# A change to a kernel

A Trainium2 kernel in Tile for eight cores. Each change is traced through the code before it is run; then its result is given, and at the end why.

## The inputs

From the reference program:

~~~python
kernel_name = 'mk_adaln_ffn_d1_seqx_r8_42eab4'
~~~

The reference program's inputs, by name, type and shape, before any split over the cores:

~~~text
x: bfloat16 [64, 32, 512]
cond_128: bfloat16 [64, 128]
L0_cond_W0: bfloat16 [128, 128]
L0_cond_b0: bfloat16 [128]
L0_cond_W1: bfloat16 [128, 128]
L0_cond_b1: bfloat16 [128]
L0_cond_W2: bfloat16 [128, 8]
L0_cond_b2: bfloat16 [8]
L0_cond_weight: bfloat16 [8, 32, 32, 1]
L0_cond_bias_k: bfloat16 [8, 32]
L0_ffn_gate_w: bfloat16 [512, 8]
L0_ffn_up_w: bfloat16 [512, 1024]
L0_ffn_down_w: bfloat16 [1024, 512]
L0_ffn_fc1_w: bfloat16 [512, 256]
L0_ffn_fc2_w: bfloat16 [256, 512]
L0_ffn_expert_w: bfloat16 [256, 256]
L0_ffn_ln_gamma: bfloat16 [512]
L0_ffn_ln_beta: bfloat16 [512]
~~~

## The kernel

This version passes the check below.

~~~python
import concourse.bass as bass
import concourse.tile as tile
from concourse import mybir
from concourse.libnrt import (
    PhysicalAddress,
    get_dma_mask_from_physical,
    logical_to_physical_core_id,
)
BF = mybir.dt.bfloat16
F32 = mybir.dt.float32
ALU = mybir.AluOpType
ACTF = mybir.ActivationFunctionType
AX = mybir.AxisListType
EPS = 1e-5
ARMS = 256
def input_shard_spec() -> dict[str, tuple]:
    eight = ("core_a", "core_b", "hbm")
    return {"x": (eight, None, None), "cond_128": (eight, None)}
def _root(arm):
    lg = arm.logical - arm.logical % 8
    phys = logical_to_physical_core_id(lg, arm.node_id_4, trn_type="TRN2")
    mask = get_dma_mask_from_physical(int(arm) % 128, phys)
    return PhysicalAddress.from_phys(phys), mask
def kernel(tc: tile.TileContext, ins: dict, outs: list) -> None:
    nc = tc.nc
    out = outs[0]
    x, cond = ins["x"], ins["cond_128"]
    POOL, SP = mybir.EngineType.Pool, mybir.EngineType.SP
    with (
        tc.tile_pool(name="w", bufs=1) as wp,
        tc.tile_pool(name="s", bufs=1) as sp,
        tc.tile_pool(name="ps_sm", bufs=2, space=bass.MemoryType.PSUM) as ps_sm,
        tc.tile_pool(name="ps_x", bufs=2, space=bass.MemoryType.PSUM) as ps_x,
        tc.tile_pool(name="ps_u", bufs=2, space=bass.MemoryType.PSUM) as ps_u,
        tc.tile_pool(name="ps_z", bufs=2, space=bass.MemoryType.PSUM) as ps_z,
        nc.allow_non_contiguous_dma(reason="small transposed loads"),
    ):
        recv = [wp.tile([128, 8, 512], BF, name=f"recv{t}") for t in range(2)]
        outsb = [wp.tile([128, 512], BF, name=f"outsb{t}") for t in range(2)]
        condT = sp.tile([128, 8], BF, name="condT")
        w0 = sp.tile([128, 128], BF, name="w0")
        w1 = sp.tile([128, 128], BF, name="w1")
        w2 = sp.tile([128, 8], BF, name="w2")
        b0 = sp.tile([128, 1], BF, name="b0")
        b1 = sp.tile([128, 1], BF, name="b1")
        b2 = sp.tile([1, 8], BF, name="b2")
        wk = sp.tile([128, 2, 32], BF, name="wk")
        bk = sp.tile([1, 256], BF, name="bk")
        gw = sp.tile([128, 4, 8], BF, name="gw")
        x_sb = wp.tile([128, 2, 512], BF, name="x_sb")
        fc1 = wp.tile([128, 4, 256], BF, name="fc1")
        ew = wp.tile([128, 2, 256], BF, name="ew")
        fc2 = wp.tile([128, 2, 512], BF, name="fc2")
        up = [wp.tile([128, 4, 512], BF, name=f"up{i}") for i in range(2)]
        dn = [wp.tile([128, 4, 512], BF, name=f"dn{i}") for i in range(2)]
        gam = wp.tile([128, 512], BF, name="gam")
        bet = wp.tile([128, 512], BF, name="bet")
        nc.sync.dma_start(out=condT[:], in_=cond[:, :].rearrange("b d -> d b"))
        nc.scalar.dma_start(out=w0[:], in_=ins["L0_cond_W0"][:, :])
        nc.gpsimd.dma_start(out=b0[:], in_=ins["L0_cond_b0"][:].rearrange("(p o) -> p o", o=1))
        nc.sync.dma_start(out=w1[:], in_=ins["L0_cond_W1"][:, :])
        nc.scalar.dma_start(out=wk[:], in_=ins["L0_cond_weight"][:, :, :, :].rearrange("(c k) o i u -> (k o) c (i u)", c=2))
        nc.gpsimd.dma_start(out=b1[:], in_=ins["L0_cond_b1"][:].rearrange("(p o) -> p o", o=1))
        nc.sync.dma_start(out=x_sb[:], in_=x[:, :, :].rearrange("(g b) i h -> (b i) g h", g=2))
        nc.scalar.dma_start(out=w2[:], in_=ins["L0_cond_W2"][:, :])
        nc.gpsimd.dma_start(out=b2[:], in_=ins["L0_cond_b2"][:].rearrange("(o k) -> o k", o=1))
        nc.gpsimd.dma_start(out=bk[:], in_=ins["L0_cond_bias_k"][:, :].rearrange("(u k) o -> u (k o)", u=1))
        nc.gpsimd.dma_start(out=gw[:], in_=ins["L0_ffn_gate_w"][:, :].rearrange("(j p) e -> p j e", p=128))
        nc.sync.dma_start(out=ew[:], in_=ins["L0_ffn_expert_w"][:, :].rearrange("(j p) m -> p j m", p=128))
        nc.sync.dma_start(out=fc2[:], in_=ins["L0_ffn_fc2_w"][:, :].rearrange("(j p) m -> p j m", p=128))
        upv = ins["L0_ffn_up_w"][:, :].rearrange("(j p) m -> p j m", p=128)
        for i in range(2):
            nc.sync.dma_start(out=up[i][:], in_=upv[:, :, i * 512:(i + 1) * 512])
        nc.sync.dma_start(out=fc1[:], in_=ins["L0_ffn_fc1_w"][:, :].rearrange("(j p) m -> p j m", p=128))
        dnv = ins["L0_ffn_down_w"][:, :].rearrange("(i j p) m -> i p j m", p=128, i=2)
        for i in range(2):
            nc.sync.dma_start(out=dn[i][:], in_=dnv[i])
        nc.gpsimd.dma_start(out=gam[:], in_=ins["L0_ffn_ln_gamma"][:].partition_broadcast(128))
        nc.gpsimd.dma_start(out=bet[:], in_=ins["L0_ffn_ln_beta"][:].partition_broadcast(128))
        ident = sp.tile([128, 128], BF, name="ident")
        mask = sp.tile([128, 4], F32, name="mask")
        ones = sp.tile([128, 128], BF, name="ones")
        warm = sp.tile([128, 512], BF, name="warm")
        nc.vector.memset(warm[:], 0.0)
        nc.vector.memset(ones[:], 1.0 / 32.0)
        epst = sp.tile([128, 1], F32, name="epst")
        nc.vector.memset(epst[:], EPS)
        onerow = sp.tile([1, 128], BF, name="onerow")
        nc.vector.memset(onerow[:], 1.0)
        nc.vector.memset(ident[:], 1.0)
        nc.gpsimd.affine_select(out=ident[:], in_=ident[:], pattern=[[-1, 128]], compare_op=ALU.is_equal,
                                fill=0.0, base=0, channel_multiplier=1)
        nc.vector.memset(mask[:], 1.0)
        nc.gpsimd.affine_select(out=mask[:], in_=mask[:], pattern=[[-32, 4]], compare_op=ALU.is_ge,
                                fill=0.0, base=0, channel_multiplier=1)
        nc.gpsimd.affine_select(out=mask[:], in_=mask[:], pattern=[[32, 4]], compare_op=ALU.is_ge,
                                fill=0.0, base=31, channel_multiplier=-1)
        wz = ps_z.tile([128, 512], F32, name="z")
        for i in range(7):
            nc.tensor.matmul(wz[:], lhsT=warm[:, :128], rhs=warm[:], start=True, stop=True)
        h1p = ps_sm.tile([128, 8], F32, name="sm")
        nc.tensor.matmul(h1p[:], lhsT=w0[:], rhs=condT[:], start=True, stop=True)
        h1 = sp.tile([128, 8], BF, name="h1")
        nc.scalar.activation(out=h1[:], in_=h1p[:], func=ACTF.Gelu, bias=b0[:, 0:1])
        h2p = ps_sm.tile([128, 8], F32, name="sm")
        nc.tensor.matmul(h2p[:], lhsT=w1[:], rhs=h1[:], start=True, stop=True)
        h2 = sp.tile([128, 8, 32], BF, name="h2")
        nc.scalar.activation(out=h2[:], in_=h2p[:].unsqueeze(2).to_broadcast([128, 8, 32]), func=ACTF.Gelu,
                             bias=b1[:, 0:1])
        lg = ps_sm.tile([128, 2, 8], F32, name="sm")
        for g in range(2):
            nc.tensor.matmul(lg[:, g, :], lhsT=h2[:, 4 * g:4 * g + 4, :].rearrange("p b i -> p (b i)"), rhs=w2[:],
                             start=True, stop=False, skip_group_check=True)
            nc.tensor.matmul(lg[:, g, :], lhsT=onerow[:], rhs=b2[:], start=False, stop=True, skip_group_check=True)
        wkr = sp.tile([128, 2, 4, 32], BF, name="wkr")
        nc.vector.tensor_copy(out=wkr[:], in_=wk[:].unsqueeze(2).to_broadcast([128, 2, 4, 32]))
        wt4 = ps_sm.tile([128, 2, 8, 32], F32, name="sm")
        for c in range(2):
            nc.tensor.matmul(wt4[:, 0, 4 * c:4 * c + 4, :].rearrange("p k o -> p (k o)"),
                             lhsT=wkr[:, c].rearrange("p b i -> p (b i)"), rhs=ident[:],
                             start=True, stop=True, skip_group_check=True)
        nc.tensor.matmul(wt4[:, 1, :, :].rearrange("p k o -> p (k o)"), lhsT=onerow[:], rhs=bk[:],
                         start=True, stop=True, skip_group_check=True)
        mx = sp.tile([128, 2], F32, name="mx")
        nc.vector.tensor_reduce(out=mx[:], in_=lg[:], axis=AX.X, op=ALU.max)
        ls = sp.tile([128, 2, 8], F32, name="ls")
        nc.vector.tensor_tensor(out=ls[:], in0=lg[:], in1=mx[:].unsqueeze(2).to_broadcast([128, 2, 8]), op=ALU.subtract)
        es = sp.tile([128, 2, 8], F32, name="es")
        nc.scalar.activation(out=es[:], in_=ls[:], func=ACTF.Exp)
        sm = sp.tile([128, 2], F32, name="smx")
        nc.vector.tensor_reduce(out=sm[:], in_=es[:], axis=AX.X, op=ALU.add)
        rs = sp.tile([128, 2], F32, name="rs")
        nc.vector.reciprocal(out=rs[:], in_=sm[:])
        bd = [sp.tile([128, 2, 4, 32], BF, name=f"bd{w}") for w in range(2)]
        for w in range(2):
            pr = sp.tile([128, 2, 32, 8], F32, name=f"pr{w}")
            ag = sp.tile([128, 2, 32], F32, name=f"ag{w}")
            for g in range(2):
                nc.vector.tensor_tensor(out=pr[:, g].rearrange("p o k -> p k o"), in0=wt4[:, w],
                                        in1=es[:, g, :].unsqueeze(2).to_broadcast([128, 8, 32]), op=ALU.mult)
            nc.vector.tensor_reduce(out=ag[:], in_=pr[:], axis=AX.X, op=ALU.add)
            for g in range(2):
                nc.vector.scalar_tensor_tensor(
                    out=bd[w][:, g], in0=ag[:, g, :].unsqueeze(1).to_broadcast([128, 4, 32]), scalar=rs[:, g:g + 1],
                    in1=mask[:].unsqueeze(2).to_broadcast([128, 4, 32]), op0=ALU.mult, op1=ALU.mult)
        et = sp.tile([128, 2, 256], BF, name="et")
        etp = ps_u.tile([128, 2, 256], F32, name="u")
        for mj in range(2):
            for lj in range(2):
                nc.tensor.matmul(etp[:, mj, lj * 128:(lj + 1) * 128], lhsT=ew[:, lj, mj * 128:(mj + 1) * 128],
                                 rhs=ident[:], start=True, stop=True, skip_group_check=True)
        nc.scalar.copy(out=et[:], in_=etp[:])
        mm = wp.tile([128, 2, 512], BF, name="mm")
        for lj in range(2):
            mp = ps_u.tile([128, 512], F32, name="u")
            for mj in range(2):
                nc.tensor.matmul(mp[:], lhsT=et[:, mj, lj * 128:(lj + 1) * 128], rhs=fc2[:, mj, :],
                                 start=mj == 0, stop=mj == 1)
            nc.scalar.copy(out=mm[:, lj, :], in_=mp[:])
        xcT = wp.tile([128, 4, 256], BF, name="xcT")
        for jj in range(2):
            xp = ps_x.tile([128, 2, 256], F32, name="xp")
            for j2 in range(2):
                j = jj * 2 + j2
                for g in range(2):
                    o = xp[:, j2, g * 128:(g + 1) * 128]
                    nc.tensor.matmul(o, lhsT=x_sb[:, g, j * 128:(j + 1) * 128],
                                     rhs=bd[0][:, g].rearrange("p b o -> p (b o)"),
                                     start=True, stop=False, skip_group_check=True)
                    nc.tensor.matmul(o, lhsT=ones[:],
                                     rhs=bd[1][:, g].rearrange("p b o -> p (b o)"),
                                     start=False, stop=True, skip_group_check=True)
            if jj == 0:
                nc.scalar.copy(out=xcT[:, 0:2, :], in_=xp[:])
            else:
                nc.vector.tensor_copy(out=xcT[:, 2:4, :], in_=xp[:])
        gp = ps_sm.tile([128, 2, 8], F32, name="sm")
        for t in range(2):
            for j in range(4):
                nc.tensor.matmul(gp[:, t, :], lhsT=xcT[:, j, t * 128:(t + 1) * 128], rhs=gw[:, j, :],
                                 start=j == 0, stop=j == 3, skip_group_check=True)
        gs = sp.tile([128, 2, 8], F32, name="gs")
        nc.scalar.copy(out=gs[:], in_=gp[:])
        top = sp.tile([128, 2, 8], F32, name="top")
        rw = sp.tile([128, 2], F32, name="rw")
        rwr = sp.tile([128, 2, 128], BF, name="rwr")
        for t in range(2):
            nc.vector.max(out=top[:, t, :], in_=gs[:, t, :])
        nc.vector.tensor_tensor(out=rw[:], in0=top[:, :, 0], in1=top[:, :, 1], op=ALU.add)
        nc.vector.tensor_copy(out=rwr[:], in_=rw[:].unsqueeze(2).to_broadcast([128, 2, 128]))
        rbp = ps_sm.tile([128, 256], F32, name="sm")
        for t in range(2):
            nc.tensor.matmul(rbp[:, t * 128:(t + 1) * 128], lhsT=rwr[:, t, :], rhs=ident[:], start=True, stop=True,
                             skip_group_check=True)
        rb = sp.tile([128, 256], F32, name="rb")
        nc.scalar.copy(out=rb[:], in_=rbp[:])
        r2 = wp.tile([128, 8, 256], BF, name="r2")
        for cc in range(4):
            u = ps_u.tile([128, 2, 256], F32, name="u")
            for c2 in range(2):
                c = cc * 2 + c2
                for j in range(4):
                    nc.tensor.matmul(u[:, c2, :], lhsT=up[c // 4][:, j, (c % 4) * 128:(c % 4 + 1) * 128],
                                     rhs=xcT[:, j, :], start=j == 0, stop=j == 3, skip_group_check=True)
            r1 = sp.tile([128, 2, 256], BF, name=f"r1_{cc}")
            nc.scalar.activation(out=r1[:], in_=u[:], func=ACTF.Relu)
            nc.vector.tensor_tensor(out=r2[:, 2 * cc:2 * cc + 2, :], in0=r1[:], in1=r1[:], op=ALU.mult)
        xl = wp.tile([128, 2, 256], BF, name="xl")
        xlp = ps_x.tile([128, 2, 256], F32, name="xp")
        for l in range(2):
            for j in range(4):
                nc.tensor.matmul(xlp[:, l, :], lhsT=fc1[:, j, l * 128:(l + 1) * 128], rhs=xcT[:, j, :],
                                 start=j == 0, stop=j == 3, skip_group_check=True)
        nc.vector.tensor_tensor(out=xl[:], in0=xlp[:], in1=rb[:].unsqueeze(1).to_broadcast([128, 2, 256]), op=ALU.mult)
        xb = wp.tile([128, 2, 512], F32, name="xb")
        nc.gpsimd.tensor_tensor(out=xb[:], in0=x_sb[:], in1=bet[:].unsqueeze(1).to_broadcast([128, 2, 512]), op=ALU.add)
        with tc.collective(replica_groups=[list(range(8))], shared_outs=[recv[0][:], recv[1][:]], sems=2) as cc_:
            for t in range(2):
                z = ps_z.tile([128, 512], F32, name="z")
                for c in range(8):
                    nc.tensor.matmul(z[:], lhsT=r2[:, c, t * 128:(t + 1) * 128], rhs=dn[c // 4][:, c % 4, :],
                                     start=c == 0, stop=False)
                for l in range(2):
                    nc.tensor.matmul(z[:], lhsT=xl[:, l, t * 128:(t + 1) * 128], rhs=mm[:, l, :],
                                     start=False, stop=l == 1)
                st = sp.tile([128, 6], F32, name=f"st{t}")
                nc.vector.bn_stats(out=st[:], in_=z[:])
                mv = sp.tile([128, 2], F32, name=f"mv{t}")
                nc.vector.bn_aggr(out=mv[:], in_=st[:])
                rstd = sp.tile([128, 1], F32, name=f"rstd{t}")
                sd = sp.tile([128, 1], F32, name=f"sd{t}")
                nc.scalar.activation(out=sd[:], in_=mv[:, 1:2], func=ACTF.Sqrt, bias=epst[:])
                nc.vector.reciprocal(out=rstd[:], in_=sd[:])
                tt = wp.tile([128, 512], F32, name=f"tt{t}")
                nc.vector.scalar_tensor_tensor(out=tt[:], in0=z[:], scalar=mv[:, 0:1], in1=gam[:], op0=ALU.subtract, op1=ALU.mult)
                nc.vector.scalar_tensor_tensor(out=outsb[t][:], in0=tt[:], scalar=rstd[:], in1=xb[:, t, :], op0=ALU.mult, op1=ALU.add)
                ov = out[:, :, :].rearrange("b i h -> (b i) h").rearrange("(r t p) h -> t p r h", t=2, p=128)
                total = 0
                for k in range(1, 8):
                    pk = logical_to_physical_core_id(k, 0, trn_type="TRN2")
                    p0 = logical_to_physical_core_id(0, 0, trn_type="TRN2")
                    total += bin(get_dma_mask_from_physical(pk, p0)).count("1")
                for arm in tc.SwitchCoreId([POOL, SP], n=ARMS):
                    r = arm.logical % 8
                    if r == 0:
                        nc.sync.dma_start(out=ov[t, :, 0, :], in_=outsb[t][:])
                        if t == 0:
                            cc_.wait_entry_barrier(synchronizes=[recv[0][:], recv[1][:]])
                        cc_.wait_inc(cc_.sems[t], total, acquire=[recv[t][:]])
                        nc.sync.dma_start(out=ov[t, :, 1:8, :], in_=recv[t][:, 1:8, :])
                    else:
                        pa, m = _root(arm)
                        cc_.remote_dma(recv[t][:, r, :], outsb[t][:], remote_sem=cc_.sems[t],
                                       pid=pa.pnc, routing_id=pa.rid, dma_engine_mask=m)
~~~

## The check

Each version is built for the chip and then run in the instruction-level simulator with its race detector on. The run must end, and the outputs must be finite and agree with the reference within bounds. A version can fail by a data race, a semaphore race, a deadlock, NaN or inf, wrong values, a read of memory that it has not written, or a refusal by the build. The simulator fills memory that was never written with NaN and refuses most reads of bytes that still belong to an earlier tile. Tile gives a tile its slot at its first write; tiles of one tag take their slots in the order in which the code first writes them, while other ready work may be reordered; a deadlock over slots is found when the kernel is built. The race detector takes semaphore waits and drains, with what follows from them, as order. Queue order serves between TensorE's matmuls and transposes, except in the row-tile case below; on another engine it does not order a compute instruction's write after an earlier compute instruction's read, whatever the distance. It also counts as data races, when nothing orders them, two engines on one PSUM bank and 32-partition quadrant, reads included; two matmuls from different row tiles of one tiling mode into one bank and quadrant; and two Pool instructions in which different Q7 cores both read or both write the same 16 partitions, the cores being counted from each operand's start partition. A wait on an engine's compute instruction covers its earlier compute instructions. Most reads of SBUF or PSUM bytes last written under another tensor's name are refused, padding included.

## Change 1, to the kernel above

~~~diff
--- before.py
+++ after.py
@@ -13,6 +13,7 @@
 AX = mybir.AxisListType
 EPS = 1e-5
 ARMS = 256
+GROUPS = ((1, 2), (4, 5), (3, 6, 7))
 def input_shard_spec() -> dict[str, tuple]:
     eight = ("core_a", "core_b", "hbm")
     return {"x": (eight, None, None), "cond_128": (eight, None)}
@@ -21,234 +22,261 @@
     phys = logical_to_physical_core_id(lg, arm.node_id_4, trn_type="TRN2")
     mask = get_dma_mask_from_physical(int(arm) % 128, phys)
     return PhysicalAddress.from_phys(phys), mask
+def _arriving(ranks):
+    p0 = logical_to_physical_core_id(0, 0, trn_type="TRN2")
+    masks = [get_dma_mask_from_physical(logical_to_physical_core_id(k, 0, trn_type="TRN2"), p0) for k in ranks]
+    return sum(bin(m).count("1") for m in masks)
 def kernel(tc: tile.TileContext, ins: dict, outs: list) -> None:
     nc = tc.nc
-    out = outs[0]
-    x, cond = ins["x"], ins["cond_128"]
-    POOL, SP = mybir.EngineType.Pool, mybir.EngineType.SP
     with (
         tc.tile_pool(name="w", bufs=1) as wp,
         tc.tile_pool(name="s", bufs=1) as sp,
-        tc.tile_pool(name="ps_sm", bufs=2, space=bass.MemoryType.PSUM) as ps_sm,
-        tc.tile_pool(name="ps_x", bufs=2, space=bass.MemoryType.PSUM) as ps_x,
-        tc.tile_pool(name="ps_u", bufs=2, space=bass.MemoryType.PSUM) as ps_u,
+        tc.tile_pool(name="ps_a", bufs=2, space=bass.MemoryType.PSUM) as ps_a,
+        tc.tile_pool(name="ps_u", bufs=4, space=bass.MemoryType.PSUM) as ps_u,
         tc.tile_pool(name="ps_z", bufs=2, space=bass.MemoryType.PSUM) as ps_z,
         nc.allow_non_contiguous_dma(reason="small transposed loads"),
+        nc.allow_low_precision("bf16 operands of matmuls"),
+        tc.manual_schedule(),
     ):
-        recv = [wp.tile([128, 8, 512], BF, name=f"recv{t}") for t in range(2)]
-        outsb = [wp.tile([128, 512], BF, name=f"outsb{t}") for t in range(2)]
-        condT = sp.tile([128, 8], BF, name="condT")
-        w0 = sp.tile([128, 128], BF, name="w0")
-        w1 = sp.tile([128, 128], BF, name="w1")
-        w2 = sp.tile([128, 8], BF, name="w2")
-        b0 = sp.tile([128, 1], BF, name="b0")
-        b1 = sp.tile([128, 1], BF, name="b1")
-        b2 = sp.tile([1, 8], BF, name="b2")
-        wk = sp.tile([128, 2, 32], BF, name="wk")
-        bk = sp.tile([1, 256], BF, name="bk")
-        gw = sp.tile([128, 4, 8], BF, name="gw")
-        x_sb = wp.tile([128, 2, 512], BF, name="x_sb")
-        fc1 = wp.tile([128, 4, 256], BF, name="fc1")
-        ew = wp.tile([128, 2, 256], BF, name="ew")
-        fc2 = wp.tile([128, 2, 512], BF, name="fc2")
-        up = [wp.tile([128, 4, 512], BF, name=f"up{i}") for i in range(2)]
-        dn = [wp.tile([128, 4, 512], BF, name=f"dn{i}") for i in range(2)]
-        gam = wp.tile([128, 512], BF, name="gam")
-        bet = wp.tile([128, 512], BF, name="bet")
-        nc.sync.dma_start(out=condT[:], in_=cond[:, :].rearrange("b d -> d b"))
-        nc.scalar.dma_start(out=w0[:], in_=ins["L0_cond_W0"][:, :])
-        nc.gpsimd.dma_start(out=b0[:], in_=ins["L0_cond_b0"][:].rearrange("(p o) -> p o", o=1))
-        nc.sync.dma_start(out=w1[:], in_=ins["L0_cond_W1"][:, :])
-        nc.scalar.dma_start(out=wk[:], in_=ins["L0_cond_weight"][:, :, :, :].rearrange("(c k) o i u -> (k o) c (i u)", c=2))
-        nc.gpsimd.dma_start(out=b1[:], in_=ins["L0_cond_b1"][:].rearrange("(p o) -> p o", o=1))
-        nc.sync.dma_start(out=x_sb[:], in_=x[:, :, :].rearrange("(g b) i h -> (b i) g h", g=2))
-        nc.scalar.dma_start(out=w2[:], in_=ins["L0_cond_W2"][:, :])
-        nc.gpsimd.dma_start(out=b2[:], in_=ins["L0_cond_b2"][:].rearrange("(o k) -> o k", o=1))
-        nc.gpsimd.dma_start(out=bk[:], in_=ins["L0_cond_bias_k"][:, :].rearrange("(u k) o -> u (k o)", u=1))
-        nc.gpsimd.dma_start(out=gw[:], in_=ins["L0_ffn_gate_w"][:, :].rearrange("(j p) e -> p j e", p=128))
-        nc.sync.dma_start(out=ew[:], in_=ins["L0_ffn_expert_w"][:, :].rearrange("(j p) m -> p j m", p=128))
-        nc.sync.dma_start(out=fc2[:], in_=ins["L0_ffn_fc2_w"][:, :].rearrange("(j p) m -> p j m", p=128))
-        upv = ins["L0_ffn_up_w"][:, :].rearrange("(j p) m -> p j m", p=128)
-        for i in range(2):
-            nc.sync.dma_start(out=up[i][:], in_=upv[:, :, i * 512:(i + 1) * 512])
-        nc.sync.dma_start(out=fc1[:], in_=ins["L0_ffn_fc1_w"][:, :].rearrange("(j p) m -> p j m", p=128))
-        dnv = ins["L0_ffn_down_w"][:, :].rearrange("(i j p) m -> i p j m", p=128, i=2)
-        for i in range(2):
-            nc.sync.dma_start(out=dn[i][:], in_=dnv[i])
-        nc.gpsimd.dma_start(out=gam[:], in_=ins["L0_ffn_ln_gamma"][:].partition_broadcast(128))
-        nc.gpsimd.dma_start(out=bet[:], in_=ins["L0_ffn_ln_beta"][:].partition_broadcast(128))
-        ident = sp.tile([128, 128], BF, name="ident")
-        mask = sp.tile([128, 4], F32, name="mask")
-        ones = sp.tile([128, 128], BF, name="ones")
-        warm = sp.tile([128, 512], BF, name="warm")
-        nc.vector.memset(warm[:], 0.0)
-        nc.vector.memset(ones[:], 1.0 / 32.0)
-        epst = sp.tile([128, 1], F32, name="epst")
-        nc.vector.memset(epst[:], EPS)
-        onerow = sp.tile([1, 128], BF, name="onerow")
-        nc.vector.memset(onerow[:], 1.0)
-        nc.vector.memset(ident[:], 1.0)
-        nc.gpsimd.affine_select(out=ident[:], in_=ident[:], pattern=[[-1, 128]], compare_op=ALU.is_equal,
-                                fill=0.0, base=0, channel_multiplier=1)
-        nc.vector.memset(mask[:], 1.0)
-        nc.gpsimd.affine_select(out=mask[:], in_=mask[:], pattern=[[-32, 4]], compare_op=ALU.is_ge,
-                                fill=0.0, base=0, channel_multiplier=1)
-        nc.gpsimd.affine_select(out=mask[:], in_=mask[:], pattern=[[32, 4]], compare_op=ALU.is_ge,
-                                fill=0.0, base=31, channel_multiplier=-1)
-        wz = ps_z.tile([128, 512], F32, name="z")
-        for i in range(7):
-            nc.tensor.matmul(wz[:], lhsT=warm[:, :128], rhs=warm[:], start=True, stop=True)
-        h1p = ps_sm.tile([128, 8], F32, name="sm")
-        nc.tensor.matmul(h1p[:], lhsT=w0[:], rhs=condT[:], start=True, stop=True)
-        h1 = sp.tile([128, 8], BF, name="h1")
-        nc.scalar.activation(out=h1[:], in_=h1p[:], func=ACTF.Gelu, bias=b0[:, 0:1])
-        h2p = ps_sm.tile([128, 8], F32, name="sm")
-        nc.tensor.matmul(h2p[:], lhsT=w1[:], rhs=h1[:], start=True, stop=True)
-        h2 = sp.tile([128, 8, 32], BF, name="h2")
-        nc.scalar.activation(out=h2[:], in_=h2p[:].unsqueeze(2).to_broadcast([128, 8, 32]), func=ACTF.Gelu,
-                             bias=b1[:, 0:1])
-        lg = ps_sm.tile([128, 2, 8], F32, name="sm")
-        for g in range(2):
-            nc.tensor.matmul(lg[:, g, :], lhsT=h2[:, 4 * g:4 * g + 4, :].rearrange("p b i -> p (b i)"), rhs=w2[:],
-                             start=True, stop=False, skip_group_check=True)
-            nc.tensor.matmul(lg[:, g, :], lhsT=onerow[:], rhs=b2[:], start=False, stop=True, skip_group_check=True)
-        wkr = sp.tile([128, 2, 4, 32], BF, name="wkr")
-        nc.vector.tensor_copy(out=wkr[:], in_=wk[:].unsqueeze(2).to_broadcast([128, 2, 4, 32]))
-        wt4 = ps_sm.tile([128, 2, 8, 32], F32, name="sm")
-        for c in range(2):
-            nc.tensor.matmul(wt4[:, 0, 4 * c:4 * c + 4, :].rearrange("p k o -> p (k o)"),
-                             lhsT=wkr[:, c].rearrange("p b i -> p (b i)"), rhs=ident[:],
-                             start=True, stop=True, skip_group_check=True)
-        nc.tensor.matmul(wt4[:, 1, :, :].rearrange("p k o -> p (k o)"), lhsT=onerow[:], rhs=bk[:],
-                         start=True, stop=True, skip_group_check=True)
-        mx = sp.tile([128, 2], F32, name="mx")
-        nc.vector.tensor_reduce(out=mx[:], in_=lg[:], axis=AX.X, op=ALU.max)
-        ls = sp.tile([128, 2, 8], F32, name="ls")
-        nc.vector.tensor_tensor(out=ls[:], in0=lg[:], in1=mx[:].unsqueeze(2).to_broadcast([128, 2, 8]), op=ALU.subtract)
-        es = sp.tile([128, 2, 8], F32, name="es")
-        nc.scalar.activation(out=es[:], in_=ls[:], func=ACTF.Exp)
-        sm = sp.tile([128, 2], F32, name="smx")
-        nc.vector.tensor_reduce(out=sm[:], in_=es[:], axis=AX.X, op=ALU.add)
-        rs = sp.tile([128, 2], F32, name="rs")
-        nc.vector.reciprocal(out=rs[:], in_=sm[:])
-        bd = [sp.tile([128, 2, 4, 32], BF, name=f"bd{w}") for w in range(2)]
-        for w in range(2):
-            pr = sp.tile([128, 2, 32, 8], F32, name=f"pr{w}")
-            ag = sp.tile([128, 2, 32], F32, name=f"ag{w}")
-            for g in range(2):
-                nc.vector.tensor_tensor(out=pr[:, g].rearrange("p o k -> p k o"), in0=wt4[:, w],
-                                        in1=es[:, g, :].unsqueeze(2).to_broadcast([128, 8, 32]), op=ALU.mult)
-            nc.vector.tensor_reduce(out=ag[:], in_=pr[:], axis=AX.X, op=ALU.add)
-            for g in range(2):
-                nc.vector.scalar_tensor_tensor(
-                    out=bd[w][:, g], in0=ag[:, g, :].unsqueeze(1).to_broadcast([128, 4, 32]), scalar=rs[:, g:g + 1],
-                    in1=mask[:].unsqueeze(2).to_broadcast([128, 4, 32]), op0=ALU.mult, op1=ALU.mult)
-        et = sp.tile([128, 2, 256], BF, name="et")
-        etp = ps_u.tile([128, 2, 256], F32, name="u")
+        _body(tc, nc, ins, outs[0], wp, sp, ps_a, ps_u, ps_z)
+def _body(tc, nc, ins, out, wp, sp, ps_a, ps_u, ps_z):
+    x, cond = ins["x"], ins["cond_128"]
+    POOL, SP, ACT = mybir.EngineType.Pool, mybir.EngineType.SP, mybir.EngineType.Activation
+    pe, act, dve, pool = nc.tensor, nc.scalar, nc.vector, nc.gpsimd
+    recv = [wp.tile([128, 8, 512], BF, name=f"recv{t}") for t in range(2)]
+    outsb = [wp.tile([128, 512], BF, name=f"outsb{t}") for t in range(2)]
+    condT = sp.tile([128, 8], BF, name="condT")
+    w0 = sp.tile([128, 128], BF, name="w0")
+    w1 = sp.tile([128, 128], BF, name="w1")
+    w2 = sp.tile([128, 8], BF, name="w2")
+    b0 = sp.tile([128, 1], BF, name="b0")
+    b1 = sp.tile([128, 1], BF, name="b1")
+    b2 = sp.tile([1, 8], BF, name="b2")
+    wk = sp.tile([128, 2, 32], BF, name="wk")
+    bk = sp.tile([8, 32], BF, name="bk")
+    gw = sp.tile([128, 4, 8], BF, name="gw")
+    x_sb = wp.tile([128, 2, 512], BF, name="x_sb")
+    fc1 = wp.tile([128, 4, 256], BF, name="fc1")
+    ew = wp.tile([128, 2, 256], BF, name="ew")
+    fc2 = wp.tile([128, 2, 512], BF, name="fc2")
+    up = [wp.tile([128, 4, 512], BF, name=f"up{i}") for i in range(2)]
+    dn = [wp.tile([128, 4, 512], BF, name=f"dn{i}") for i in range(2)]
+    gam = wp.tile([128, 512], BF, name="gam")
+    bet = wp.tile([128, 512], BF, name="bet")
+    ident = sp.tile([128, 128], BF, name="ident")
+    warm = sp.tile([128, 512], BF, name="warm")
+    sel4 = sp.tile([128, 4], BF, name="sel4")
+    selb = sp.tile([8, 8, 128], BF, name="selb")
+    onerow = sp.tile([1, 128], BF, name="onerow")
+    epst = sp.tile([128, 1], F32, name="epst")
+    dum = sp.tile([128, 1], F32, name="dum")
+    nc.sync.dma_start(out=condT[:], in_=cond[:, :].rearrange("b d -> d b"))
+    act.dma_start(out=w0[:], in_=ins["L0_cond_W0"][:, :])
+    pool.dma_start(out=b0[:], in_=ins["L0_cond_b0"][:].rearrange("(p o) -> p o", o=1))
+    dve.memset(warm[:], 0.0)
+    dve.memset(epst[:], EPS)
+    dve.memset(ident[:], 1.0)
+    dve.memset(sel4[:], 1.0)
+    dve.memset(onerow[:], 1.0)
+    dve.memset(selb[:], 1.0)
+    nc.sync.dma_start(out=w1[:], in_=ins["L0_cond_W1"][:, :])
+    act.dma_start(out=w2[:], in_=ins["L0_cond_W2"][:, :])
+    pool.dma_start(out=b1[:], in_=ins["L0_cond_b1"][:].rearrange("(p o) -> p o", o=1))
+    act.dma_start(out=wk[:], in_=ins["L0_cond_weight"][:, :, :, :].rearrange("(c k) o i u -> (k o) c (i u)", c=2))
+    nc.sync.dma_start(out=x_sb[:], in_=x[:, :, :].rearrange("(g b) i h -> (b i) g h", g=2))
+    act.activation(out=dum[:], in_=epst[:], func=ACTF.Gelu)
+    pool.dma_start(out=b2[:], in_=ins["L0_cond_b2"][:].rearrange("(o k) -> o k", o=1))
+    pool.affine_select(out=ident[:], in_=ident[:], pattern=[[-1, 128]], compare_op=ALU.is_equal,
+                       fill=0.0, base=0, channel_multiplier=1)
+    pool.affine_select(out=sel4[:], in_=sel4[:], pattern=[[-32, 4]], compare_op=ALU.is_equal,
+                       fill=0.0, base=0, channel_multiplier=1)
+    pool.affine_select(out=selb[:], in_=selb[:], pattern=[[-1, 8], [0, 128]], compare_op=ALU.is_equal,
+                       fill=0.0, base=0, channel_multiplier=1)
+    pool.dma_start(out=bk[:], in_=ins["L0_cond_bias_k"][:, :])
+    pool.dma_start(out=gw[:], in_=ins["L0_ffn_gate_w"][:, :].rearrange("(j p) e -> p j e", p=128))
+    pool.dma_start(out=gam[:], in_=ins["L0_ffn_ln_gamma"][:].partition_broadcast(128))
+    pool.dma_start(out=bet[:], in_=ins["L0_ffn_ln_beta"][:].partition_broadcast(128))
+    nc.sync.dma_start(out=ew[:], in_=ins["L0_ffn_expert_w"][:, :].rearrange("(j p) m -> p j m", p=128))
+    nc.sync.dma_start(out=fc2[:], in_=ins["L0_ffn_fc2_w"][:, :].rearrange("(j p) m -> p j m", p=128))
+    upv = ins["L0_ffn_up_w"][:, :].rearrange("(j p) m -> p j m", p=128)
+    for i in range(2):
+        nc.sync.dma_start(out=up[i][:], in_=upv[:, :, i * 512:(i + 1) * 512])
+    nc.sync.dma_start(out=fc1[:], in_=ins["L0_ffn_fc1_w"][:, :].rearrange("(j p) m -> p j m", p=128))
+    dnv = ins["L0_ffn_down_w"][:, :].rearrange("(i j p) m -> i p j m", p=128, i=2)
+    for i in range(2):
+        nc.sync.dma_start(out=dn[i][:], in_=dnv[i])
+    wz = ps_z.tile([128, 512], F32, name="z")
+    def dummy(n, count=1):
+        for _ in range(count):
+            pe.matmul(wz[:, :n], lhsT=warm[:, :128], rhs=warm[:, :n], start=True, stop=True)
+    dummy(256, 9)
+    h1p = ps_a.tile([128, 8], F32, name="a")
+    pe.matmul(h1p[:], lhsT=w0[:], rhs=condT[:], start=True, stop=True)
+    h1 = sp.tile([128, 8], BF, name="h1")
+    act.activation(out=h1[:], in_=h1p[:], func=ACTF.Gelu, bias=b0[:, 0:1])
+    dummy(128, 4)
+    h2p = ps_a.tile([128, 8], F32, name="a")
+    pe.matmul(h2p[:], lhsT=w1[:], rhs=h1[:], start=True, stop=True)
+    h2 = sp.tile([128, 8, 32], BF, name="h2")
+    act.activation(out=h2[:], in_=h2p[:].unsqueeze(2).to_broadcast([128, 8, 32]), func=ACTF.Gelu, bias=b1[:, 0:1])
+    act.activation(out=dum[:], in_=epst[:], func=ACTF.Exp)
+    wkr = sp.tile([128, 2, 4, 32], BF, name="wkr")
+    dve.tensor_copy(out=wkr[:], in_=wk[:].unsqueeze(2).to_broadcast([128, 2, 4, 32]))
+    wtp = ps_u.tile([128, 8, 32], F32, name="u")
+    for c in range(2):
+        pe.matmul(wtp[:, 4 * c:4 * c + 4, :].rearrange("p k o -> p (k o)"),
+                  lhsT=wkr[:, c].rearrange("p b i -> p (b i)"), rhs=ident[:],
+                  start=True, stop=True, skip_group_check=True)
+    wt = sp.tile([128, 32, 8], BF, name="wt")
+    dve.tensor_copy(out=wt[:].rearrange("p o k -> p k o"), in_=wtp[:])
+    dummy(128, 2)
+    lg = ps_a.tile([128, 2, 8], F32, name="a")
+    for g in range(2):
+        pe.matmul(lg[:, g, :], lhsT=h2[:, 4 * g:4 * g + 4, :].rearrange("p b i -> p (b i)"), rhs=w2[:],
+                  start=True, stop=False, skip_group_check=True)
+        pe.matmul(lg[:, g, :], lhsT=onerow[:], rhs=b2[:], start=False, stop=True, skip_group_check=True)
+    mx = sp.tile([128, 2], F32, name="mx")
+    dve.tensor_reduce(out=mx[:], in_=lg[:], axis=AX.X, op=ALU.max, negate=True)
+    es = sp.tile([128, 2, 8], F32, name="es")
+    sm = sp.tile([128, 2], F32, name="smx")
+    for g in range(2):
+        act.activation(out=es[:, g, :], in_=lg[:, g, :], func=ACTF.Exp, bias=mx[:, g:g + 1], accum_out=sm[:, g:g + 1])
+    act.activation(out=dum[:], in_=epst[:], func=ACTF.Sqrt)
+    et = sp.tile([128, 2, 256], BF, name="et")
+    etp = ps_u.tile([128, 2, 256], F32, name="u")
+    for mj in range(2):
+        for lj in range(2):
+            pe.matmul(etp[:, mj, lj * 128:(lj + 1) * 128], lhsT=ew[:, lj, mj * 128:(mj + 1) * 128],
+                      rhs=ident[:], start=True, stop=True, skip_group_check=True)
+    act.copy(out=et[:], in_=etp[:])
+    rs = sp.tile([128, 2], F32, name="rs")
+    dve.reciprocal(out=rs[:], in_=sm[:])
+    att = sp.tile([128, 2, 8], BF, name="att")
+    dve.tensor_tensor(out=att[:], in0=es[:], in1=rs[:].unsqueeze(2).to_broadcast([128, 2, 8]), op=ALU.mult)
+    atp = ps_a.tile([8, 8], F32, name="a")
+    for g in range(2):
+        pe.matmul(atp[:, 4 * g:4 * g + 4], lhsT=att[:, g, :], rhs=sel4[:], start=True, stop=True, skip_group_check=True)
+    attT = sp.tile([8, 8], BF, name="attT")
+    act.copy(out=attT[:], in_=atp[:])
+    ag = sp.tile([128, 2, 32], BF, name="ag")
+    for g in range(2):
+        pr = sp.tile([128, 32, 8], BF, name=f"pr{g}")
+        dve.tensor_tensor(out=pr[:], in0=wt[:], in1=att[:, g, :].unsqueeze(1).to_broadcast([128, 32, 8]), op=ALU.mult)
+        dve.tensor_reduce(out=ag[:, g, :], in_=pr[:], axis=AX.X, op=ALU.add)
+    mm = wp.tile([128, 2, 512], BF, name="mm")
+    mps = []
+    for lj in range(1):
+        mp = ps_u.tile([128, 512], F32, name="u")
         for mj in range(2):
-            for lj in range(2):
-                nc.tensor.matmul(etp[:, mj, lj * 128:(lj + 1) * 128], lhsT=ew[:, lj, mj * 128:(mj + 1) * 128],
-                                 rhs=ident[:], start=True, stop=True, skip_group_check=True)
-        nc.scalar.copy(out=et[:], in_=etp[:])
-        mm = wp.tile([128, 2, 512], BF, name="mm")
-        for lj in range(2):
-            mp = ps_u.tile([128, 512], F32, name="u")
-            for mj in range(2):
-                nc.tensor.matmul(mp[:], lhsT=et[:, mj, lj * 128:(lj + 1) * 128], rhs=fc2[:, mj, :],
-                                 start=mj == 0, stop=mj == 1)
-            nc.scalar.copy(out=mm[:, lj, :], in_=mp[:])
-        xcT = wp.tile([128, 4, 256], BF, name="xcT")
+            pe.matmul(mp[:], lhsT=et[:, mj, lj * 128:(lj + 1) * 128], rhs=fc2[:, mj, :], start=mj == 0, stop=mj == 1)
+        mps.append(mp)
+    bip = ps_a.tile([8, 32], F32, name="a")
+    pe.matmul(bip[:], lhsT=attT[:], rhs=bk[:], start=True, stop=True)
+    bi = sp.tile([8, 32], BF, name="bi")
+    act.copy(out=bi[:], in_=bip[:])
+    xcT = wp.tile([128, 4, 256], BF, name="xcT")
+    xps = [ps_u.tile([128, 2, 256], F32, name="u") for _ in range(2)]
+    bbp = ps_a.tile([128, 256], F32, name="a")
+    for g in range(2):
         for jj in range(2):
-            xp = ps_x.tile([128, 2, 256], F32, name="xp")
             for j2 in range(2):
-                j = jj * 2 + j2
-                for g in range(2):
-                    o = xp[:, j2, g * 128:(g + 1) * 128]
-                    nc.tensor.matmul(o, lhsT=x_sb[:, g, j * 128:(j + 1) * 128],
-                                     rhs=bd[0][:, g].rearrange("p b o -> p (b o)"),
-                                     start=True, stop=False, skip_group_check=True)
-                    nc.tensor.matmul(o, lhsT=ones[:],
-                                     rhs=bd[1][:, g].rearrange("p b o -> p (b o)"),
-                                     start=False, stop=True, skip_group_check=True)
-            if jj == 0:
-                nc.scalar.copy(out=xcT[:, 0:2, :], in_=xp[:])
-            else:
-                nc.vector.tensor_copy(out=xcT[:, 2:4, :], in_=xp[:])
-        gp = ps_sm.tile([128, 2, 8], F32, name="sm")
+                j = 2 * jj + j2
+                for b in range(4):
+                    pe.matmul(xps[jj][:, j2, (4 * g + b) * 32:(4 * g + b + 1) * 32],
+                              lhsT=x_sb[32 * b:32 * b + 32, g, j * 128:(j + 1) * 128],
+                              rhs=ag[32 * b:32 * b + 32, g, :], start=True, stop=True, skip_group_check=True)
+        if g == 0:
+            for b in range(8):
+                pe.matmul(bbp[:, b * 32:(b + 1) * 32], lhsT=selb[:, b, :], rhs=bi[:], start=True, stop=True,
+                          skip_group_check=True)
+    bb = sp.tile([128, 256], F32, name="bb")
+    act.copy(out=bb[:], in_=bbp[:])
+    act.copy(out=mm[:, 0, :], in_=mps[0][:])
+    for j in range(4):
+        dve.tensor_tensor(out=xcT[:, j, :], in0=xps[j // 2][:, j % 2, :], in1=bb[:], op=ALU.add)
+    mp = ps_u.tile([128, 512], F32, name="u")
+    for mj in range(2):
+        pe.matmul(mp[:], lhsT=et[:, mj, 128:256], rhs=fc2[:, mj, :], start=mj == 0, stop=mj == 1)
+    act.copy(out=mm[:, 1, :], in_=mp[:])
+    gp = ps_a.tile([128, 2, 8], F32, name="a")
+    for t in range(2):
+        for j in range(4):
+            pe.matmul(gp[:, t, :], lhsT=xcT[:, j, t * 128:(t + 1) * 128], rhs=gw[:, j, :],
+                      start=j == 0, stop=j == 3, skip_group_check=True)
+    gs = sp.tile([128, 2, 8], F32, name="gs")
+    act.copy(out=gs[:], in_=gp[:])
+    top = sp.tile([128, 2, 8], F32, name="top")
+    rw = sp.tile([128, 2], F32, name="rw")
+    rwr = sp.tile([128, 2, 128], BF, name="rwr")
+    for t in range(2):
+        dve.max(out=top[:, t, :], in_=gs[:, t, :])
+    dve.tensor_tensor(out=rw[:], in0=top[:, :, 0], in1=top[:, :, 1], op=ALU.add)
+    dve.tensor_copy(out=rwr[:], in_=rw[:].unsqueeze(2).to_broadcast([128, 2, 128]))
+    r2 = wp.tile([128, 8, 256], BF, name="r2")
+    rb = sp.tile([128, 256], F32, name="rb")
+    for cc in range(4):
+        u = ps_u.tile([128, 2, 256], F32, name="u")
+        for c2 in range(2):
+            c = cc * 2 + c2
+            for j in range(4):
+                pe.matmul(u[:, c2, :], lhsT=up[c // 4][:, j, (c % 4) * 128:(c % 4 + 1) * 128],
+                          rhs=xcT[:, j, :], start=j == 0, stop=j == 3, skip_group_check=True)
+        r1 = sp.tile([128, 2, 256], BF, name=f"r1_{cc}")
+        act.activation(out=r1[:], in_=u[:], func=ACTF.Relu)
+        dve.tensor_tensor(out=r2[:, 2 * cc:2 * cc + 2, :], in0=r1[:], in1=r1[:], op=ALU.mult)
+        if cc == 1:
+            rbp = ps_a.tile([128, 256], F32, name="a")
+            for t in range(2):
+                pe.matmul(rbp[:, t * 128:(t + 1) * 128], lhsT=rwr[:, t, :], rhs=ident[:], start=True, stop=True,
+                          skip_group_check=True)
+            act.copy(out=rb[:], in_=rbp[:])
+    xl = wp.tile([128, 2, 256], BF, name="xl")
+    xlp = ps_u.tile([128, 2, 256], F32, name="u")
+    for l in range(2):
+        for j in range(4):
+            pe.matmul(xlp[:, l, :], lhsT=fc1[:, j, l * 128:(l + 1) * 128], rhs=xcT[:, j, :],
+                      start=j == 0, stop=j == 3, skip_group_check=True)
+    dve.tensor_tensor(out=xl[:], in0=xlp[:], in1=rb[:].unsqueeze(1).to_broadcast([128, 2, 256]), op=ALU.mult)
+    xb = wp.tile([128, 2, 512], F32, name="xb")
+    pool.tensor_tensor(out=xb[:], in0=x_sb[:], in1=bet[:].unsqueeze(1).to_broadcast([128, 2, 512]), op=ALU.add)
+    ov = out[:, :, :].rearrange("b i h -> (b i) h").rearrange("(r t p) h -> t p r h", t=2, p=128)
+    with tc.collective(replica_groups=[list(range(8))], shared_outs=[recv[0][:], recv[1][:]],
+                       sems=2 * len(GROUPS)) as cc_:
         for t in range(2):
-            for j in range(4):
-                nc.tensor.matmul(gp[:, t, :], lhsT=xcT[:, j, t * 128:(t + 1) * 128], rhs=gw[:, j, :],
-                                 start=j == 0, stop=j == 3, skip_group_check=True)
-        gs = sp.tile([128, 2, 8], F32, name="gs")
-        nc.scalar.copy(out=gs[:], in_=gp[:])
-        top = sp.tile([128, 2, 8], F32, name="top")
-        rw = sp.tile([128, 2], F32, name="rw")
-        rwr = sp.tile([128, 2, 128], BF, name="rwr")
-        for t in range(2):
-            nc.vector.max(out=top[:, t, :], in_=gs[:, t, :])
-        nc.vector.tensor_tensor(out=rw[:], in0=top[:, :, 0], in1=top[:, :, 1], op=ALU.add)
-        nc.vector.tensor_copy(out=rwr[:], in_=rw[:].unsqueeze(2).to_broadcast([128, 2, 128]))
-        rbp = ps_sm.tile([128, 256], F32, name="sm")
-        for t in range(2):
-            nc.tensor.matmul(rbp[:, t * 128:(t + 1) * 128], lhsT=rwr[:, t, :], rhs=ident[:], start=True, stop=True,
-                             skip_group_check=True)
-        rb = sp.tile([128, 256], F32, name="rb")
-        nc.scalar.copy(out=rb[:], in_=rbp[:])
-        r2 = wp.tile([128, 8, 256], BF, name="r2")
-        for cc in range(4):
-            u = ps_u.tile([128, 2, 256], F32, name="u")
-            for c2 in range(2):
-                c = cc * 2 + c2
-                for j in range(4):
-                    nc.tensor.matmul(u[:, c2, :], lhsT=up[c // 4][:, j, (c % 4) * 128:(c % 4 + 1) * 128],
-                                     rhs=xcT[:, j, :], start=j == 0, stop=j == 3, skip_group_check=True)
-            r1 = sp.tile([128, 2, 256], BF, name=f"r1_{cc}")
-            nc.scalar.activation(out=r1[:], in_=u[:], func=ACTF.Relu)
-            nc.vector.tensor_tensor(out=r2[:, 2 * cc:2 * cc + 2, :], in0=r1[:], in1=r1[:], op=ALU.mult)
-        xl = wp.tile([128, 2, 256], BF, name="xl")
-        xlp = ps_x.tile([128, 2, 256], F32, name="xp")
-        for l in range(2):
-            for j in range(4):
-                nc.tensor.matmul(xlp[:, l, :], lhsT=fc1[:, j, l * 128:(l + 1) * 128], rhs=xcT[:, j, :],
-                                 start=j == 0, stop=j == 3, skip_group_check=True)
-        nc.vector.tensor_tensor(out=xl[:], in0=xlp[:], in1=rb[:].unsqueeze(1).to_broadcast([128, 2, 256]), op=ALU.mult)
-        xb = wp.tile([128, 2, 512], F32, name="xb")
-        nc.gpsimd.tensor_tensor(out=xb[:], in0=x_sb[:], in1=bet[:].unsqueeze(1).to_broadcast([128, 2, 512]), op=ALU.add)
-        with tc.collective(replica_groups=[list(range(8))], shared_outs=[recv[0][:], recv[1][:]], sems=2) as cc_:
-            for t in range(2):
-                z = ps_z.tile([128, 512], F32, name="z")
-                for c in range(8):
-                    nc.tensor.matmul(z[:], lhsT=r2[:, c, t * 128:(t + 1) * 128], rhs=dn[c // 4][:, c % 4, :],
-                                     start=c == 0, stop=False)
-                for l in range(2):
-                    nc.tensor.matmul(z[:], lhsT=xl[:, l, t * 128:(t + 1) * 128], rhs=mm[:, l, :],
-                                     start=False, stop=l == 1)
-                st = sp.tile([128, 6], F32, name=f"st{t}")
-                nc.vector.bn_stats(out=st[:], in_=z[:])
-                mv = sp.tile([128, 2], F32, name=f"mv{t}")
-                nc.vector.bn_aggr(out=mv[:], in_=st[:])
-                rstd = sp.tile([128, 1], F32, name=f"rstd{t}")
-                sd = sp.tile([128, 1], F32, name=f"sd{t}")
-                nc.scalar.activation(out=sd[:], in_=mv[:, 1:2], func=ACTF.Sqrt, bias=epst[:])
-                nc.vector.reciprocal(out=rstd[:], in_=sd[:])
-                tt = wp.tile([128, 512], F32, name=f"tt{t}")
-                nc.vector.scalar_tensor_tensor(out=tt[:], in0=z[:], scalar=mv[:, 0:1], in1=gam[:], op0=ALU.subtract, op1=ALU.mult)
-                nc.vector.scalar_tensor_tensor(out=outsb[t][:], in0=tt[:], scalar=rstd[:], in1=xb[:, t, :], op0=ALU.mult, op1=ALU.add)
-                ov = out[:, :, :].rearrange("b i h -> (b i) h").rearrange("(r t p) h -> t p r h", t=2, p=128)
-                total = 0
-                for k in range(1, 8):
-                    pk = logical_to_physical_core_id(k, 0, trn_type="TRN2")
-                    p0 = logical_to_physical_core_id(0, 0, trn_type="TRN2")
-                    total += bin(get_dma_mask_from_physical(pk, p0)).count("1")
-                for arm in tc.SwitchCoreId([POOL, SP], n=ARMS):
-                    r = arm.logical % 8
-                    if r == 0:
-                        nc.sync.dma_start(out=ov[t, :, 0, :], in_=outsb[t][:])
-                        if t == 0:
-                            cc_.wait_entry_barrier(synchronizes=[recv[0][:], recv[1][:]])
-                        cc_.wait_inc(cc_.sems[t], total, acquire=[recv[t][:]])
-                        nc.sync.dma_start(out=ov[t, :, 1:8, :], in_=recv[t][:, 1:8, :])
-                    else:
-                        pa, m = _root(arm)
-                        cc_.remote_dma(recv[t][:, r, :], outsb[t][:], remote_sem=cc_.sems[t],
-                                       pid=pa.pnc, routing_id=pa.rid, dma_engine_mask=m)
+            z = ps_z.tile([128, 512], F32, name="z")
+            for c in range(8):
+                pe.matmul(z[:], lhsT=r2[:, c, t * 128:(t + 1) * 128], rhs=dn[c // 4][:, c % 4, :],
+                          start=c == 0, stop=False)
+            for l in range(2):
+                pe.matmul(z[:], lhsT=xl[:, l, t * 128:(t + 1) * 128], rhs=mm[:, l, :], start=False, stop=l == 1)
+            st = sp.tile([128, 6], F32, name=f"st{t}")
+            dve.bn_stats(out=st[:], in_=z[:])
+            mv = sp.tile([128, 2], F32, name=f"mv{t}")
+            dve.bn_aggr(out=mv[:], in_=st[:])
+            sd = sp.tile([128, 1], F32, name=f"sd{t}")
+            act.activation(out=sd[:], in_=mv[:, 1:2], func=ACTF.Sqrt, bias=epst[:])
+            tt = wp.tile([128, 512], F32, name=f"tt{t}")
+            dve.scalar_tensor_tensor(out=tt[:], in0=z[:], scalar=mv[:, 0:1], in1=gam[:], op0=ALU.subtract, op1=ALU.mult)
+            rstd = sp.tile([128, 1], F32, name=f"rstd{t}")
+            dve.reciprocal(out=rstd[:], in_=sd[:])
+            dve.scalar_tensor_tensor(out=outsb[t][:], in0=tt[:], scalar=rstd[:], in1=xb[:, t, :], op0=ALU.mult, op1=ALU.add)
+            for arm in tc.SwitchCoreId([POOL, SP], n=ARMS):
+                r = arm.logical % 8
+                if r == 0:
+                    nc.sync.dma_start(out=ov[t, :, 0, :], in_=outsb[t][:])
+                    if t == 0:
+                        cc_.wait_entry_barrier(synchronizes=[recv[0][:], recv[1][:]])
+                    for q, ranks in enumerate(GROUPS):
+                        cc_.wait_inc(cc_.sems[t * len(GROUPS) + q], _arriving(ranks),
+                                     acquire=[recv[t][:, k, :] for k in ranks])
+                        lo = ranks[0]
+                        if ranks[-1] - lo == len(ranks) - 1:
+                            nc.sync.dma_start(out=ov[t, :, lo:ranks[-1] + 1, :], in_=recv[t][:, lo:ranks[-1] + 1, :])
+                        else:
+                            nc.sync.dma_start(out=ov[t, :, 3, :], in_=recv[t][:, 3, :])
+                            nc.sync.dma_start(out=ov[t, :, 6:8, :], in_=recv[t][:, 6:8, :])
+                else:
+                    q = [r in ranks for ranks in GROUPS].index(True)
+                    pa, m = _root(arm)
+                    cc_.remote_dma(recv[t][:, r, :], outsb[t][:], remote_sem=cc_.sems[t * len(GROUPS) + q],
+                                   pid=pa.pnc, routing_id=pa.rid, dma_engine_mask=m)
~~~

### Trace

1. The diff, hunk by hunk.
 - `GROUPS` and `_arriving` are new: arrival counts for rank groups (1,2), (4,5), (3,6,7).
 - Pools: `ps_sm` and `ps_x` go. `ps_a` has 2 slots, `ps_u` 4 and `ps_z` 2. `tc.manual_schedule()` and `allow_low_precision` are entered.
 - Loads: `bk` becomes [8, 32]. `mask` and `ones` go; `sel4` [128, 4], `selb` [8, 8, 128] and `dum` are new.
 - Conditioning: `wtp` is copied to `wt`. The softmax uses a negated max and `accum_out`. `att`, `atp`, `attT`, `ag`, `bip` and `bi` are new; `bd` is gone.
 - x mixing: the block-diagonal K=128 matmuls become K=32 matmuls per batch into `xps`, with the bias from `bbp` and `bb` added on VectorE.
 - Expert product: `mp` is split into two parts around the mixing.
 - FFN: `rbp` moves to cc == 1, and `xlp` takes tag "u".
 - Collective: 6 semaphores instead of 2, with group-wise waits and output DMAs.

2. PSUM space. 2 + 4 + 2 slots of one bank each make 8 banks, which is the whole of PSUM. The largest tile is [128, 512] fp32, or [128, 2, 256] fp32: 2048 bytes, one bank. It fits exactly.

3. Can tag "u" deadlock with four slots? First writes run wtp, etp, mp(0), xps0, xps1, mp(1), u0 to u3, xlp.
 - xps1 needs wtp's slot, freed by `dve.tensor_copy(out=wt...)`, which depends only on earlier matmuls.
 - mp(1) needs etp's slot, freed by `act.copy(out=et[:]...)`, also earlier.
 - u0 needs mp(0), freed by `act.copy(out=mm[:, 0, :]...)`. On ACT that follows the `bb` copy, whose matmuls precede u0 on PE.
 - u1 and u2 need xps0 and xps1, freed by the VectorE adds. u3 needs mp(1), freed by the second `mm` copy. xlp needs u0, freed by its Relu.
 
 Every release lies earlier in written order, so no cycle forms.

4. Tag "a" with two slots: h1p, h2p, lg, atp, bip, bbp, gp, rbp. lg reuses h1p after the first Gelu. atp reuses h2p after the second. bip needs lg, read by the max and the two Exps. bbp needs atp, freed by the `attT` copy. gp needs bip, freed by the `bi` copy, and rbp needs bbp, freed by the `bb` copy. This tag is clear too.

5. Are the new selectors fully written, and is the arithmetic right? `sel4` keeps 1.0 where p - 32j = 0, so `atp[k, 4g+b]` is `att[32b, g, k]`. All 32 rows of one b hold the same softmax, because h2 is broadcast over i. `attT` [8 k, 8 b] against `bk` [8 k, 32 o] gives `bi[b, o]`. `selb[p, b, m]` is 1 where p = b, so `bbp[:, 32b:32b+32]` is `bi[b]` on all 128 partitions. Memsets precede the selects, and `sm` is written by both `accum_out` columns before the reciprocal. With `mx` negated, the Exp computes exp(lg - max). The values agree with the old weighted sum.

6. The mixing loop:
 `pe.matmul(xps[jj][:, j2, (4 * g + b) * 32:(4 * g + b + 1) * 32], lhsT=x_sb[32 * b:32 * b + 32, g, ...], rhs=ag[32 * b:32 * b + 32, g, :], start=True, stop=True, ...)`.
 - First trip, g=0, jj=0, j2=0, b=0: operands on partitions 0-31, output on 128 partitions, columns 0:32 of xps0.
 - Next, b=1: operands on partitions 32-63, columns 32:64 of the same xps0.
 - b=2 and b=3 start at partitions 64 and 96, columns 64:96 and 96:128.
 - Middle, g=0, jj=1, j2=0: the same four row starts into xps1. Last, g=1, jj=1, j2=1, b=3: rows 96-127, xps1 columns 480:512.
 
 Numerically each column block is sum over i of x times ag, written once with start=True, so clearing the bits harms nothing. Both operands start on the same 32-row group, so the tile position is legal.

7. Do the four b matmuls meet the row-tile rule? By the Trainium skill's TensorE page, the start partition of `lhsT` and `rhs` chooses the row tile, so b = 0..3 are row tiles 0, 32, 64 and 96 of one mode (32 rows by 128 columns). Matmuls on distinct row groups run concurrently, with starts about 4 ns apart. Each output covers all four quadrants of one bank. The skill's PSUM page says different row tiles may not access one bank at the same time, that software must order them, and that two such writes into one bank and quadrant raise the collision even at distinct columns.

8. Does anything order b=0 before b=1? Both are on `pe` and write disjoint columns of `xps[0]`. No other engine reads or writes between them, and no wait or drain stands there. The first consumer is `dve.tensor_tensor(out=xcT[:, j, :]...)`, after the whole loop. Tile gives two TensorE instructions queue order only, which the check does not accept across row tiles. Disjoint columns do not help, since the rule counts bank and quadrant. The pair is unordered on every schedule, on every core.

9. Other small-K matmuls. `onerow` (K=1), `selb` with `bi` (K=8), and `attT` with `bk` (K=8) all start at partition 0, one row tile. In `lg` the K=128 matmul and the K=1 matmul are different tiling modes. These add no second instance of the fault.

10. The collective. Semaphore index is t*3 + q. Group 0 collects ranks 1 and 2, and each sender finds q by membership of its r, so each semaphore receives exactly the mask counts that `_arriving(ranks)` sums. Ranks 1-7 appear once each. For (3, 6, 7), 7 - 3 = 4 differs from 2, so slots 3 and 6:8 are stored separately after the same wait; every output row is stored once. The entry barrier wait stands at t=0 before the first group wait. Nothing opens here.

11. Weighing. Slots, values, semaphores and output coverage hold. The row-tiled writes of step 6 into one bank collide by the check's own rule, with no ordering between neighbours, on every run. They come well before the collective. The forecast is a PSUM data race between matmuls of different row tiles, first at b=0 and b=1 of `xps[0]`.

Verdict before the run: it fails with a data race (chance of passing: 4 in 100).

### Result

The version failed with a data race.

~~~text
concourse.bass_interp.WorkerRaceCondition: Worker process crashed during simulation: 1 (exit code 1), 2 (exit code 1), 3 (exit code 1), 4 (exit code 1), 5 (exit code 1), 6 (exit code 1), 7 (exit code 1), 8 (exit code 1)
Worker 1 raised bass_rust.PsumBankConflict: PSUM bank conflict (core 0): PE WRITE(u_248) and the earlier PE WRITE(u_248) both use PSUM bank 3, partitions 0-31, and nothing orders them: the earlier instruction is PE instruction #66 and engine PE is only synchronized with PE instructions through #58. PSUM collision: two Tensor Engine matmuls from different row tiles (stationary operands at SBUF partitions 0 and 32, tiling mode 32x128) write the same PSUM bank quadrant (partitions 0-127 and 0-127) without ordering. The PE array runs different row tiles of one tiling mode concurrently; on trn2 thi [cut]
Prior Instruction I-251 :  PE Matmult wait:S[DVE_88]>=13 out=[dt.float32@u_248_set:[[512, 128], [1, 32]]] in=[dt.bfloat16@ag_232_set:[[64, 32], [1, 32]], dt.bfloat16@x_sb_125_set:[[1024, 32], [1, 128]]] start_tensor_calc=True stop_tensor_calc=True tile_size=(32, 128) tile_position=(0, 0) ldweights=False  layer=timed_kernel
Current Instruction I-252 :  PE Matmult out=[dt.float32@u_248_set+32:[[512, 128], [1, 32]]] in=[dt.bfloat16@ag_232_set+2048:[[64, 32], [1, 32]], dt.bfloat16@x_sb_125_set+32768:[[1024, 32], [1, 128]]] start_tensor_calc=True stop_tensor_calc=True tile_size=(32, 128) tile_position=(32, 0) ldweights=False  layer=timed_kernel
Prior Instruction Traceback:
File "kernel.py", line 41, in kernel
_body(tc, nc, ins, outs[0], wp, sp, ps_a, ps_u, ps_z)
File "kernel.py", line 185, in _body
pe.matmul(xps[jj][:, j2, (4 * g + b) * 32:(4 * g + b + 1) * 32],
~~~

## Trying a fix

Steps 6 to 8 found it: I-251 and I-252 are the b=0 and b=1 matmuls, positions (0, 0) and (32, 0), mode 32x128, both writing bank 3 under u_248, unordered (#66 against #58). Each row tile needs its own bank, and `mps[0]` must free one earlier.

~~~diff
--- before.py
+++ after.py
@@ -175,6 +175,7 @@
     bi = sp.tile([8, 32], BF, name="bi")
     act.copy(out=bi[:], in_=bip[:])
+    act.copy(out=mm[:, 0, :], in_=mps[0][:])
     xcT = wp.tile([128, 4, 256], BF, name="xcT")
-    xps = [ps_u.tile([128, 2, 256], F32, name="u") for _ in range(2)]
+    xps = [ps_u.tile([128, 4, 2, 32], F32, name="u") for _ in range(4)]
     bbp = ps_a.tile([128, 256], F32, name="a")
     for g in range(2):
@@ -183,5 +184,5 @@
                 j = 2 * jj + j2
                 for b in range(4):
-                    pe.matmul(xps[jj][:, j2, (4 * g + b) * 32:(4 * g + b + 1) * 32],
+                    pe.matmul(xps[b][:, j, g, :],
                               lhsT=x_sb[32 * b:32 * b + 32, g, j * 128:(j + 1) * 128],
                               rhs=ag[32 * b:32 * b + 32, g, :], start=True, stop=True, skip_group_check=True)
@@ -192,7 +193,9 @@
     bb = sp.tile([128, 256], F32, name="bb")
     act.copy(out=bb[:], in_=bbp[:])
-    act.copy(out=mm[:, 0, :], in_=mps[0][:])
-    for j in range(4):
-        dve.tensor_tensor(out=xcT[:, j, :], in0=xps[j // 2][:, j % 2, :], in1=bb[:], op=ALU.add)
+    for b in range(4):
+        for g in range(2):
+            lo = (4 * g + b) * 32
+            dve.tensor_tensor(out=xcT[:, :, lo:lo + 32], in0=xps[b][:, :, g, :],
+                              in1=bb[:, lo:lo + 32].unsqueeze(1).to_broadcast([128, 4, 32]), op=ALU.add)
     mp = ps_u.tile([128, 512], F32, name="u")
     for mj in range(2):
~~~

Each `xps[b]` now receives one row tile only, where queue order serves. Four tiles fill tag "u", so the fourth needs the slot of `mps[0]`; its copy now precedes the mixing and avoids a cycle through `bb`. The eight adds cover all columns of `xcT` once and free the slots for `mp` and `u`. PSUM stays at 8 banks. The remaining risk is a later fault in the collective, unseen because the run stopped early. Chance of passing: 86 in 100.

The patched version passed the check.

The run confirms that a bank per row tile removes the collision and that the later code passes in the simulator; the patched version was not run on a chip. The patch cures the fault, keeping the K=32 matmuls. "Each row tile needs its own bank" is too strong: a wait between the writes would order them too. Given up: `mp(1)` took the freed slot of `etp`, and now waits for the adds on `xps[0]`. The moved `mm` copy was not tested alone.

## Why change 1 failed

The deciding rule is on the Trainium skill's TensorE and PSUM pages: row tiles of one mode run concurrently and may not write one bank and quadrant together without ordering, even at disjoint columns. Before the change the masked `bd` allowed K=128 operands, a single row tile.

The same fault is to be expected on a chip: the PSUM page measured error 1004 for such writes at 4 or more fp32 columns, and these write 32. This kernel was not run on a chip.

The trace in hindsight. The forecast was right, and steps 6 to 8 decided it. The message reports the pair that they named, for worker 1, whose error is the one printed; all eight workers crashed.

Step 1 has one slip, which does not bear on the verdict: it lists `ag` as new, though the old kernel already had an fp32 `ag` of the same shape for each `w`.

The failing version was built and reached the simulation, and a deadlock over slots is found at the build, so the conclusion of steps 2 to 4 that the slots suffice holds. The softmax values and the collective (steps 5 and 10) are not settled by the failing run, which stopped earlier. The patched version keeps those lines and passed the check. Its order of "u" tiles differs, so for step 3 it is the failing version's own build that counts.

To carry over. Where small-K matmuls have operands at different start partitions, as when a K=128 matmul is split into K=32 matmuls, check that matmuls of different row tiles of one tiling mode do not write the same PSUM bank and quadrant without a wait or an explicit drain that orders them, even at disjoint columns.
